# A change to a kernel

A Trainium2 kernel in raw Bass. Each change is traced through the code before it is run; then its result is given, and at the end why.

## The inputs

From the reference program:

~~~python
kernel_name = 'mk_gnn_resnorm_d1_gnn_r32_26100f'
_drawn_inputs = setup_inputs
def setup_inputs(seed: int=0):
    np.random.seed(seed)
    _w = jnp.asarray
    def _rec_inputs():
        import jax
        import jax.numpy as jnp
        _gk = jax.random.key(seed)
        x = -0.000202 + 1 * jax.random.normal(jax.random.fold_in(_gk, 1), (3125, 64), jnp.float32)
        _s = jax.random.randint(jax.random.fold_in(_gk, 2), (50000,), 0, 3125, jnp.int32)
        _d = jax.random.randint(jax.random.fold_in(_gk, 3), (50000,), 0, 3125, jnp.int32)
        _loop = jnp.arange(3125, dtype=jnp.int32)
        src = jnp.concatenate([_s, _d, _loop])
        dst = jnp.concatenate([_d, _s, _loop])
        _o = jnp.argsort(dst, stable=True)
        src = src[_o]
        dst = dst[_o]
        edge_attr_32 = -5.16925e-05 + 1.00005 * jax.random.normal(jax.random.fold_in(_gk, 12), (103125, 32), jnp.float32)
        return (x, src, dst, edge_attr_32)
    x, src, dst, edge_attr_32 = _rec_inputs()
    def _L0_gnn_setup():
        import jax, jax.numpy as jnp
        import numpy as np
        N_NODES = 3125
        N_EDGES = 100000
        EDGE_OUT = 32
        HID = 128
        NODE_OUT = 64
        N_GRAPHS = 16
        key = jax.random.key(seed)
        ks = jax.random.split(key, 9)
        x = jax.random.normal(ks[0], (N_NODES, 64), dtype=jnp.float32)
        edge_index = jax.random.randint(ks[1], (2, N_EDGES), 0, N_NODES, dtype=jnp.int64)
        edge_attr = jax.random.normal(ks[2], (N_EDGES, EDGE_OUT), dtype=jnp.float32)
        u = jax.random.normal(ks[3], (N_GRAPHS, 1), dtype=jnp.float32)
        batch = jnp.sort(jax.random.randint(ks[4], (N_NODES,), 0, N_GRAPHS, dtype=jnp.int64))
        d_in = 3 * EDGE_OUT + 1
        W1 = jax.random.normal(ks[5], (d_in, HID), dtype=jnp.float32) / np.sqrt(d_in)
        b1 = jnp.zeros((HID,), dtype=jnp.float32)
        W2 = jax.random.normal(ks[6], (HID, NODE_OUT), dtype=jnp.float32) / np.sqrt(HID)
        b2 = jnp.zeros((NODE_OUT,), dtype=jnp.float32)
        return {'x': x, 'edge_index': edge_index, 'edge_attr': edge_attr, 'u': u, 'batch': batch, 'W1': W1, 'b1': b1, 'W2': W2, 'b2': b2}
    _L0_gnn_all = _L0_gnn_setup()
    _L0_gnn_in = {k: v for k, v in _L0_gnn_all.items() if k in ('u', 'W1', 'b1', 'W2', 'b2')}
    del _L0_gnn_all
    return {'x': x, 'src': src, 'dst': dst, 'edge_attr_32': edge_attr_32, 'L0_gnn_u': _L0_gnn_in['u'], 'L0_gnn_W1': _L0_gnn_in['W1'], 'L0_gnn_b1': _L0_gnn_in['b1'], 'L0_gnn_W2': _L0_gnn_in['W2'], 'L0_gnn_b2': _L0_gnn_in['b2']}
def setup_inputs(seed=0):
    import zlib
    import numpy as np
    out = dict(_drawn_inputs(seed))
    spreads = {'L0_gnn_b1': (0.0, 0.278), 'L0_gnn_b2': (0.0, 0.1)}
    factors = {'L0_gnn_u': 2.897}
    for name, (base, spread) in spreads.items():
        noise = np.random.default_rng([zlib.crc32(name.encode()), seed]).standard_normal(out[name].shape)
        drawn = base * np.exp(spread * noise) if base else spread * noise
        out[name] = jnp.asarray(drawn.astype(out[name].dtype))
    for name, factor in factors.items():
        out[name] = (out[name] * factor).astype(out[name].dtype)
    return out
~~~

## The kernel

This version passes the check below. Parts that the changes do not touch are left out, as marked.

~~~python
import concourse.bass as bass
from concourse import mybir
from contextlib import ExitStack
F32 = mybir.dt.float32
BF16 = mybir.dt.bfloat16
F16 = mybir.dt.float16
I32 = mybir.dt.int32
U32 = mybir.dt.uint32
ALU = mybir.AluOpType
ACT = mybir.ActivationFunctionType
AX = mybir.AxisListType
P = 128
N_NODES = 3125
N_EDGES = 103125
FE = 32
FN = 64
FR = 2 * FE
HID = 128
LO = 33
HI = P - LO
BT = 8
GB = 10
HALF = GB // 2
GT = GB * BT
N_GROUPS = N_EDGES // (P * GT)
N_BATCH = N_GROUPS * GB
MAIN = N_GROUPS * GT
REST = N_EDGES - P * MAIN
REST_T = REST // P
TAIL = REST - P * REST_T
# ... lines 31 to 37 stand in the diff
NODE_J = N_NODES // NODE_P
CHUNK = 134
FMAX = 3.4028234663852886e38
ROUND = 12582912.0
EPS = 1e-5
RING_J = 5
FIRST_GROUP = [sum(PARTS[:s]) for s in range(NP_ + 1)]
M = [PARTS[s] * GT + (RT if s == NP_ - 1 else 0) for s in range(NP_)]
CHUNKS = []
for _m in M:
    _n = -(-_m // CHUNK)
    _step = -(-_m // _n)
# ... lines 50 to 64 stand in the diff
    ends_d = [nc.dram_tensor(f"ends_{s}", [HI * LO], F32, kind="Internal").ap() for s in range(NP_)]
    counts_d = [nc.dram_tensor(f"counts_{s}", [HI * LO], F32, kind="Internal").ap() for s in range(NP_)]
    def by_partition(a):
        return a.rearrange("(p n) -> p n", p=NODE_P)
    with ExitStack() as ctx:
        def sb(name, shape, dt=F32):
            return ctx.enter_context(nc.sbuf_tensor(name, shape, dt))
        def bank(name, dt=F32):
            return ctx.enter_context(nc.psum_tensor(name, [P, 512 if dt == F32 else 1024], dt))
        def sem(name):
            return ctx.enter_context(nc.semaphore(name))
# ... lines 76 to 81 left out
        row_f = sb("row_f", [P, 1])
# ... lines 83 to 86 left out
        before = sb("before", [P, P], BF16)
# ... lines 88 to 104 left out
        runs = sb("runs", [P, 2, LO, SLOT])
# ... lines 106 to 111 left out
        place = sb("place", [P, GB, BT], U32)
# ... lines 113 to 115 left out
        has_n = sb("has_n", [NODE_P, NP_, NODE_J])
        cap_n = sb("cap_n", [NODE_P, NP_, NODE_J])
# ... lines 118 to 120 left out
        at_n = sb("at_n", [NODE_P, NP_, NODE_J], U32)
        head_p = sb("head_p", [NODE_P, RING_J, P], BF16)
        head_c = sb("head_c", [NODE_P, RING_J, MMAX], BF16)
        same = sb("same", [P, MMAX])
        cap = sb("cap", [P, MMAX])
# ... lines 126 to 131 stand in the diff
        xs = sb("xs", [P, 2, CHUNK, FE])
        rs = sb("rs", [P, 2, CHUNK, FR])
        last = sb("last", [P, FR])
# ... lines 135 to 139 left out
        carry = sb("carry", [P, FR])
        mended = sb("mended", [P, NP_, FR])
        got = sb("got", [NODE_P, 2, NODE_J, FR])
        feat = sb("feat", [NODE_P, NODE_J, 3 * FE])
        cnt_all = sb("cnt_all", [NODE_P, NODE_J])
        cnt_1 = sb("cnt_1", [NODE_P, NODE_J])
        inv = sb("inv", [NODE_P, NODE_J])
        has_all = sb("has_all", [NODE_P, NODE_J])
# ... lines 148 to 150 left out
        b1_s = sb("b1_s", [HID, 1])
        bias1 = sb("bias1", [HID, 1])
        w2_s = sb("w2_s", [HID, FN])
        b2_s = sb("b2_s", [1, FN])
# ... lines 155 to 160 stand in the diff
        y = rs[0:NODE_P, 0, 0:NODE_J, :]
        sq = rs[0:NODE_P, 0, NODE_J:2 * NODE_J, :]
        o_s = rs[0:NODE_P, 0, 2 * NODE_J:3 * NODE_J, :]
        mean = sb("mean", [NODE_P, NODE_J])
        var = sb("var", [NODE_P, NODE_J])
        std = sb("std", [NODE_P, NODE_J])
        rstd = sb("rstd", [NODE_P, NODE_J])
        hot_tp = [bank(f"hot_tp{k}", BF16) for k in range(2)]
        match = [bank(f"match{k}") for k in range(2)]
        steps_p = bank("steps_p")
        entry_p = bank("entry_p")
        hist_p = bank("hist_p")
        misc_p = bank("misc_p")
# ... lines 174 to 196 left out
        picked_ready = sem("picked_ready")
# ... lines 198 to 209 left out
        rs_out = [sem(f"rs_out{k}") for k in range(2)]
# ... lines 211 to 213 left out
        carry_tr = sem("carry_tr")
        carry_ready = sem("carry_ready")
        mend_in = sem("mend_in")
# ... lines 217 to 222 stand in the diff
        ft_p = sem("ft_p")
        ft_ready = sem("ft_ready")
        h_p = sem("h_p")
        h_ready = sem("h_ready")
# ... lines 227 to 232 stand in the diff
            return [p for p in PLAN if p[0] == kind]
        def batches(s):
            return FIRST_GROUP[s] * GB, FIRST_GROUP[s + 1] * GB, s == NP_ - 1
        class Steps:
            def __init__(self):
                self.n = 0
            def inc(self, ins):
                ins.then_inc(dve_step, 1)
                self.n = self.n + 1
            def wait(self, eng):
                eng.wait_ge(dve_step, self.n)
        block = ctx.enter_context(nc.Block())
        @block.sync
        def _(sp):
            sp.dma_start(key_i[:, 0:MAIN], src[0:P * MAIN].rearrange("(p t) -> p t", p=P)).then_inc(key_loaded, 16)
            sp.dma_start(key_i[:, MAIN:MAIN + REST_T],
                         src[P * MAIN:N_EDGES - TAIL].rearrange("(p t) -> p t", p=P)).then_inc(key_loaded, 16)
            sp.wait_ge(made, 1)
# ... lines 251 to 253 left out
            def load_rows(g):
                for h in range(2):
                    if not (isinstance(g, int) and g == 0):
                        sp.wait_ge(scattered, g * GB - GB + HALF * h + HALF)
# ... lines 258 to 266 left out
            sp.dma_start(b2_s[:, :], b2.rearrange("(a n) -> a n", a=1)).then_inc(w_loaded, 16)
            sp.dma_start(x_s[:, :, :].rearrange("p a b -> p (a b)"),
                         x.rearrange("(p j) f -> p (j f)", p=NODE_P)).then_inc(x_loaded, 16)
            def load_chunk(s, c):
                k = FIRST_CHUNK[s] + c
                if c == 0:
                    sp.wait_ge(scattered, batches(s)[1] + (s == NP_ - 1))
                    if s == NP_ - 1:
                        sp.wait_ge(pad_out, 16)
                if k >= 2:
                    sp.wait_ge(scanned, k - 1)
                a, b = CHUNKS[s][c]
                sp.dma_start(xs[:, k % 2, 0:b - a, :].rearrange("p a b -> p (a b)"),
                             sorted_d[s].rearrange("(p m) f -> p (m f)", p=P)[:, a * FE:b * FE]).then_inc(xs_in[k % 2], 16)
            for s in range(NP_):
# ... lines 282 to 287 left out
                if s == NP_ - 1:
                    sp.wait_ge(scattered, N_BATCH - GB + 1)
                    sp.dma_start(rows[:, 0, 0:REST_T, :].rearrange("p a b -> p (a b)"),
                                 edges[P * MAIN:N_EDGES - TAIL, :].rearrange("(p t) f -> p (t f)", p=P)).then_inc(rest_in, 16)
# ... lines 292 to 300 stand in the diff
            pool.iota(diff[:, :], pattern=[[1, P]], base=0, channel_multiplier=-1).then_inc(made, 1)
            pool.iota(ramp_i[:, :], pattern=[[1, 512]], base=0, channel_multiplier=0).then_inc(made, 1)
            pool.iota(row0[:, :], pattern=[[0, 1]], base=0, channel_multiplier=1).then_inc(made, 1)
            pool.iota(slot_i[:, :], pattern=[[0, LO], [1, SLOT]], base=0, channel_multiplier=0).then_inc(made, 1)
            def scatter_tile(s, slot, t, n, par):
                pool.indirect_dma_start(
                    out=sorted_d[s], out_offset=bass.IndirectOffsetOnAxis(ap=place[0:n, slot, t:t + 1], axis=0),
                    in_=rows[0:n, slot, t, :], in_offset=None).then_inc(scat[par], 16)
            def retire(b, par, only=None):
                pool.wait_ge(scat[par], (b - par) * (8 * BT) + 16 * BT if only is None else only)
                pool.sem_inc(scattered, 1)
            def scatter_group(s, g, at_start=False):
                for k in range(GB):
                    b = g * GB + k
                    pool.wait_ge(place_ready, b + 1)
                    if k % HALF == 0:
                        pool.wait_ge(rows_in[k // HALF], g * 16 + 16)
# ... lines 318 to 322 left out
            def mend_rows(s):
                k0, k1 = FIRST_CHUNK[s], FIRST_CHUNK[s + 1]
                pool.wait_ge(carry_ready, s + 1)
                for par in range(2):
                    n = len([k for k in range(k1) if k % 2 == par])
                    if n:
                        pool.wait_ge(rs_out[par], 16 * n)
# ... lines 330 to 336 stand in the diff
                    in_=mended[:, s, :], in_offset=None).then_inc(mend_out, 16)
            def fetch_nodes(s):
                pool.wait_ge(mend_out, 16 * (s + 1))
                if s >= 2:
                    pool.wait_ge(got_used, s - 1)
# ... lines 342 to 355 stand in the diff
                    pool.wait_ge(rest_in, 32)
                    for t in range(RT):
                        scatter_tile(NP_ - 1, 0, t, P if t < REST_T else TAIL, 0)
                    retire(N_BATCH - 1, 1)
# ... lines 360 to 367 stand in the diff
            def copy_batch(b, par, nt=BT):
                act.wait_ge(step_cnt, b + 1)
                if not (isinstance(b, int) and b < 2):
                    act.wait_ge(parts_ready, b - 1)
                nc.scalar.copy(steps[0:HI, par, :, 1:1 + nt],
                               steps_p[0:HI, 0:LO * BT].rearrange("p (l t) -> p l t", t=BT)[:, :, 0:nt]).then_inc(steps_ready, 1)
# ... lines 374 to 388 left out
            for step in PLAN:
                if step[0] == "count":
                    s = step[1]
                    act.wait_ge(table_ready, s + 1)
                    act.dma_start(ends_d[s].rearrange("(p n) -> p n", p=HI), ends[0:HI, :]).then_inc(table_out, 16)
                    act.dma_start(counts_d[s].rearrange("(p n) -> p n", p=HI), hist[0:HI, :]).then_inc(table_out, 16)
                elif step[0] == "load":
                    s = step[1]
                    act.wait_ge(table_out, 32 * (s + 1))
                    act.dma_start(end_n[:, s, :], by_partition(ends_d[s][0:N_NODES])).then_inc(table_in, 16)
                    act.dma_start(cnt_n[:, s, :], by_partition(counts_d[s][0:N_NODES])).then_inc(table_in, 16)
                elif step[0] == "place":
                    if not started:
                        started = True
                        copy_batch(0, 0)
                    def pair(b0, short_next=False):
# ... lines 405 to 412 stand in the diff
                    with act.Fori(first_b, last_b - 2 * short, 2) as b:
                        pair(b)
                    if short:
# ... lines 416 to 418 left out
                elif step[0] == "scan":
# ... lines 420 to 423 left out
                    act.dma_start(scanned_d[s].rearrange("(p m) f -> p (m f)", p=P)[:, a * FR:b * FR],
                                  rs[:, k % 2, 0:b - a, :].rearrange("p a b -> p (a b)")).then_inc(rs_out[k % 2], 16)
                elif step[0] == "carry" and step[1] == 0:
                    act.wait_ge(const_ready, 1)
                    act.dma_start(sorted_d[NP_ - 1][P * M[NP_ - 1] - PAD:P * M[NP_ - 1], :],
                                  ramp32[0:PAD, 0:FE]).then_inc(pad_out, 16)
# ... lines 430 to 444 stand in the diff
                pe.wait_ge(c_hot, a + 1)
                for t in range(nt):
                    ins = nc.tensor.matmul(hist_p[0:HI, 0:LO], hot_c[:, par, t, 0:HI], hot_c[:, par, t, HI:P],
# ... lines 448 to 484 left out
            for step in PLAN:
                if step[0] == "count":
                    s = step[1]
                    a0, a1, short = batches(s)
# ... lines 489 to 506 left out
                    if s == NP_ - 1:
                        pe.wait_ge(w_loaded, 96)
                        pe.wait_ge(table_ready, NP_)
                        nc.tensor.matmul(hist_p[:, 200:201], w1_u[:, :], u_s[:, :], start=True, stop=True).then_inc(bias_p, 1)
                        nc.tensor.matmul(hist_p[0:NODE_P, 128:128 + FN], one_row[:, 0:NODE_P], b2_s[:, :],
                                         start=True, stop=True).then_inc(bias_p, 1)
                elif step[0] == "place":
                    if not started:
                        started = True
                        turn_batch(0, 0)
                    def pair(b0, short_next=False):
# ... lines 518 to 525 stand in the diff
                    with pe.Fori(first_b, last_b - 2 * short, 2) as b:
                        pair(b)
                    if short:
# ... lines 529 to 543 left out
                elif step[0] == "carry":
# ... lines 545 to 551 left out
                    pe.wait_ge(carried_ready, s + 1)
                    nc.tensor.transpose(misc_p[:, 3 * P:3 * P + FR], carried[:, :], ident[0:FR, 0:FR]).then_inc(carry_tr, 1)
# ... lines 554 to 574 stand in the diff
                    nc.tensor.matmul(match[q % 2][:, 0:n], w1_s[:, :], ft[:, q % 2, 0:n],
                                     start=True, stop=True).then_inc(h_p, 1)
                if k >= 2:
                    q = k - 2
# ... lines 579 to 585 stand in the diff
                                               start=True, stop=True)
                    ins.then_inc(y_p, 1)
        @block.vector
        def _(dve):
# ... lines 590 to 596 left out
            def count_batch(a, par, nt=BT):
                if not (isinstance(a, int) and a < 2):
                    dve.wait_ge(c_used, a - 1)
                one_hots(hot_c[:, par, :, :], a * BT, nt).then_inc(c_hot, 1)
            def hot_batch(b, par, nt=BT):
                if not (isinstance(b, int) and b < 2):
                    dve.wait_ge(hot_tr, b - 1)
                    dve.wait_ge(picked_ready, b - 1)
                one_hots(hot[:, par, :, :], b * BT, nt).then_inc(hot_ready, 1)
            BSTEPS = 4
            def place_batch(b, par, slot, n0, nt=BT, nxt=BT, ring_used=True):
                dve.wait_ge(steps_ready, b + 1)
                dve.wait_ge(dve_step, n0)
                v.tensor_copy(steps[0:HI, par, :, 0], runs[0:HI, 1 - par, :, SLOT - 1]).then_inc(dve_step, 1)
                dve.wait_ge(dve_step, n0 + 1)
                flat = lambda a: a[0:HI, par, :, :].rearrange("p a b -> p (a b)")
                v.tensor_tensor_scan(flat(runs), keep[0:HI, :], flat(steps), 0.0, ALU.mult, ALU.add).then_inc(dve_step, 1)
                dve.wait_ge(dve_step, n0 + 2)
                if not (isinstance(b, int) and b < 2):
                    dve.wait_ge(entry_ready, b - 1)
                v.tensor_copy(flat(part1), flat(runs)).then_inc(dve_step, 1)
                dve.wait_ge(dve_step, n0 + 3)
                v.tensor_tensor(flat(part2), flat(runs), flat(part1), ALU.subtract).then_inc(parts_ready, 1)
                if nxt:
                    hot_batch(b + 1, 1 - par, nxt)
                dve.wait_ge(entry_ready, b + 1)
                v.tensor_tensor(picked[:, 0:nt, :], entry_p[:, 0:nt * LO].rearrange("p (t l) -> p t l", l=LO),
                                hot[:, par, 0:nt, HI:P], ALU.mult).then_inc(picked_ready, 1)
                dve.wait_ge(picked_ready, b + 1)
                v.tensor_reduce(base[:, 0:nt], picked[:, 0:nt, :], AX.X, ALU.add).then_inc(dve_step, 1)
                dve.wait_ge(dve_step, n0 + 4)
                dve.wait_ge(rank_ready, b * 2 + 2)
                if ring_used:
                    dve.wait_ge(scattered, b - GB + 1)
                v.tensor_tensor(place[:, slot, 0:nt], base[:, 0:nt], rank[:, par, 0:nt], ALU.add).then_inc(place_ready, 1)
# ... lines 632 to 644 left out
            v.memset(runs[:, :, :, :], 0.0)
# ... lines 646 to 651 stand in the diff
            st.wait(dve)
            st.inc(v.tensor_scalar(hi_f[:, :], key_f[:, :], 1.0 / LO, 0.5 / LO - 0.5, ALU.mult, ALU.add))
            st.wait(dve)
            st.inc(v.tensor_scalar(hi_f[:, :], hi_f[:, :], ROUND, ROUND, ALU.add, ALU.subtract))
            st.wait(dve)
            v.tensor_copy(hi_b[:, :], hi_f[:, :])
            st.inc(v.scalar_tensor_tensor(lo_b[:, :], hi_f[:, :], -float(LO), key_f[:, :], ALU.mult, ALU.add))
            st.wait(dve)
            started = False
            rings = 0
            for step in PLAN:
                if step[0] == "count":
                    s = step[1]
                    a0, a1, short = batches(s)
# ... lines 666 to 680 left out
                    st.wait(dve)
                    st.inc(v.tensor_tensor_scan(incl[0:HI, :], ones_lo[0:HI, :], hist[0:HI, :], 0.0, ALU.mult, ALU.add))
                    st.wait(dve)
                    st.inc(v.tensor_copy(tot1[0:HI, :], incl[0:HI, LO - 1:LO]))
                    st.wait(dve)
                    v.tensor_tensor(tot2[0:HI, :], incl[0:HI, LO - 1:LO], tot1[0:HI, :], ALU.subtract).then_inc(hist_read, 1)
                    dve.wait_ge(offs_ready, s + 1)
                    st.inc(v.tensor_scalar(ends[0:HI, :], incl[0:HI, :], hist_p[0:HI, 64:65], None, ALU.add))
                    st.wait(dve)
                    v.tensor_tensor(starts[0:HI, s, :], ends[0:HI, :], hist[0:HI, :], ALU.subtract).then_inc(table_ready, 1)
                    dve.wait_ge(table_ready, s + 1)
                elif step[0] == "place":
# ... lines 693 to 725 stand in the diff
                elif step[0] == "heads":
# ... lines 727 to 732 left out
                    st.wait(dve)
                    st.inc(v.tensor_scalar(hp_n[:, :], beg_n[:, :], 1.0 / M[s], 0.5 / M[s] - 0.5, ALU.mult, ALU.add))
                    st.inc(v.tensor_scalar(cap_n[:, s, :], has_n[:, s, :], 2.0, 1.0, ALU.mult, ALU.subtract))
                    st.wait(dve)
                    st.inc(v.tensor_scalar(hp_n[:, :], hp_n[:, :], ROUND, ROUND, ALU.add, ALU.subtract))
                    st.inc(v.tensor_scalar(cap_n[:, s, :], cap_n[:, s, :], FMAX, None, ALU.mult))
                    st.wait(dve)
                    st.inc(v.scalar_tensor_tensor(hc_n[:, :], hp_n[:, :], -float(M[s]), beg_n[:, :], ALU.mult, ALU.add))
                    st.wait(dve)
                    st.inc(v.scalar_tensor_tensor(hp_n[:, :], has_n[:, s, :], -2.0 * P, hp_n[:, :], ALU.mult, ALU.add))
                    st.wait(dve)
                    st.inc(v.tensor_scalar(hp_n[:, :], hp_n[:, :], 2.0 * P, None, ALU.add))
                    st.wait(dve)
# ... lines 746 to 759 left out
                    st.wait(dve)
# ... lines 761 to 763 left out
                    st.wait(dve)
                    st.inc(v.tensor_reduce(first[:, :], far[:, 1:m], AX.X, ALU.min))
                    st.inc(v.tensor_scalar(cap[:, 0:m], same[:, 0:m], 2.0, 1.0, ALU.mult, ALU.subtract))
                    st.wait(dve)
                    st.inc(v.tensor_scalar(cap[:, 0:m], cap[:, 0:m], FMAX, None, ALU.mult))
# ... lines 769 to 775 stand in the diff
                    st.wait(dve)
                    st.inc(v.tensor_scalar(mend_at[:, s:s + 1], mend_f[:, :], -1.0, None, ALU.add))
                    st.wait(dve)
                elif step[0] == "scan":
# ... lines 780 to 784 left out
                    if k >= 2:
                        dve.wait_ge(rs_out[k % 2], 16 * (k // 2))
# ... lines 787 to 797 left out
                elif step[0] == "carry":
# ... lines 799 to 807 left out
                    st.wait(dve)
                    mx = slice(FE, FR)
                    for t in (link_a, link_b):
                        st.inc(v.tensor_scalar(t[mx, :], t[mx, :], 2.0, 1.0, ALU.mult, ALU.subtract))
                        st.wait(dve)
                        st.inc(v.tensor_scalar(t[mx, :], t[mx, :], FMAX, None, ALU.mult))
                        st.wait(dve)
# ... lines 815 to 818 left out
                    st.wait(dve)
# ... lines 820 to 822 left out
                    v.tensor_copy(carry[:, :], misc_p[:, 3 * P:3 * P + FR]).then_inc(carry_ready, 1)
                elif step[0] == "mend":
# ... lines 825 to 827 left out
                    v.tensor_tensor(mended[:, s, 0:FE], mended[:, s, 0:FE], carry[:, 0:FE], ALU.add)
                    v.tensor_tensor(mended[:, s, FE:FR], mended[:, s, FE:FR], carry[:, FE:FR], ALU.max).then_inc(mend_done, 1)
                elif step[0] == "fetched":
                    s = step[1]
                    dve.wait_ge(fetch_in, 16 * NODE_J * (s + 1))
                    shape = [NODE_P, NODE_J, FE]
                    g = got[:, s % 2, :, :]
                    a_sum, a_max = feat[:, :, 0:FE], feat[:, :, FE:2 * FE]
                    m_sum = a_sum if s == 0 else g[:, :, 0:FE]
                    m_max = a_max if s == 0 else g[:, :, FE:FR]
                    ins = v.tensor_tensor(m_sum, g[:, :, 0:FE], has_n[:, s, :].unsqueeze(2).to_broadcast(shape), ALU.mult)
# ... lines 839 to 841 left out
                    if s:
                        st.inc(ins)
                        st.wait(dve)
                        v.tensor_tensor(a_sum, a_sum, m_sum, ALU.add)
                        ins = v.tensor_tensor(a_max, a_max, m_max, ALU.max)
# ... lines 847 to 902 stand in the diff
    import concourse.bacc as _bacc
# ... lines 904 to 915 left out
~~~

## The check

Each version is built for the chip and then run in the instruction-level simulator with its race detector on. The run must end, and the outputs must be finite and agree with the reference within bounds. A version can fail by a data race, a semaphore race, a deadlock, NaN or inf, wrong values, a read of memory that it has not written, or a refusal by the build. The simulator fills memory that was never written with NaN and refuses most reads of bytes that still belong to an earlier tile. The race detector takes semaphore waits and drains, with what follows from them, as order. Queue order serves between TensorE's matmuls and transposes, except in the row-tile case below; on another engine it does not order a compute instruction's write after an earlier compute instruction's read, whatever the distance. It also counts as data races, when nothing orders them, two engines on one PSUM bank and 32-partition quadrant, reads included; two matmuls from different row tiles of one tiling mode into one bank and quadrant; and two Pool instructions in which different Q7 cores both read or both write the same 16 partitions, the cores being counted from each operand's start partition. A wait on an engine's compute instruction covers its earlier compute instructions. Most reads of SBUF or PSUM bytes last written under another tensor's name are refused, padding included.

## Change 1, to the kernel above

~~~diff
--- before.py
+++ after.py
@@ -31,7 +31,7 @@
 RT = REST_T + (TAIL > 0)
 TILES = MAIN + RT
 PAD = P * RT - REST
-PARTS = [1, 5, 4]
+PARTS = [2, 5, 3]
 NP_ = len(PARTS)
 SLOT = BT + 1
 NODE_P = 125
@@ -50,15 +50,18 @@
     CHUNKS.append([(c * _step, min((c + 1) * _step, _m)) for c in range(_n)])
 FIRST_CHUNK = [sum(len(c) for c in CHUNKS[:s]) for s in range(NP_ + 1)]
 MMAX = max(M)
-PLAN = [("count", 0), ("place", 0, 1), ("count", 1), ("load", 0), ("place", 1, 2),
-        ("heads", 0), ("scan", 0, 0), ("carry", 0), ("place", 2, 3), ("mend", 0),
-        ("load", 1), ("place", 3, 4), ("fetched", 0), ("count", 2), ("place", 4, 6), ("place", 6, 7),
-        ("heads", 1), ("scan", 1, 0), ("scan", 1, 1), ("scan", 1, 2), ("carry", 1),
-        ("place", 7, 8), ("load", 2), ("place", 8, 9), ("mend", 1), ("place", 9, 10), ("rest",), ("fetched", 1),
-        ("heads", 2), ("scan", 2, 0), ("scan", 2, 1), ("scan", 2, 2), ("carry", 2), ("mend", 2), ("fetched", 2)]
-POOL_PLAN = [("scatter", 0, 1), ("scatter", 1, 2), ("mend", 0), ("scatter", 2, 3), ("fetch", 0),
-             ("scatter", 3, 6), ("scatter", 6, 8), ("mend", 1), ("scatter", 8, 9), ("fetch", 1),
-             ("scatter", 9, 10), ("rest",), ("mend", 2), ("fetch", 2)]
+PLAN = [("count", 0), ("place", 0, 10), ("count", 1), ("load", 0), ("place", 10, 15),
+        ("heads", 0), ("scan", 0, 0), ("scan", 0, 1), ("carry", 0), ("place", 15, 20), ("mend", 0),
+        ("load", 1), ("place", 20, 30), ("count", 2), ("place", 30, 35), ("place", 35, 40),
+        ("heads", 1), ("scan", 1, 0), ("place", 40, 42), ("scan", 1, 1), ("place", 42, 45),
+        ("scan", 1, 2), ("carry", 1), ("place", 45, 46), ("load", 2), ("place", 46, 47), ("mend", 1),
+        ("place", 47, 50), ("rest",), ("heads", 2), ("scan", 2, 0), ("fetched", 0), ("scan", 2, 1), ("carry", 2),
+        ("fetched", 1), ("mend", 2)]
+POOL_PLAN = [("scatter", 0, 2), ("scatter", 2, 3), ("mend", 0), ("scatter", 3, 4), ("put", 0),
+             ("scatter", 4, 7), ("scatter", 7, 9), ("mend", 1), ("scatter", 9, 10),
+             ("rest",), ("put", 1), ("fetch", 0), ("fetch", 1), ("mend", 2), ("put", 2), ("fetch", 2)]
+for _s, _c in enumerate(CHUNKS):
+    assert [p[2] for p in PLAN if p[:2] == ("scan", _s)] == list(range(len(_c)))
 def gnn_kernel(nc, x, src, edges, u, w1, b1, w2, b2, out):
     sorted_d = [nc.dram_tensor(f"sorted_{s}", [P * M[s], FE], F32, kind="Internal").ap() for s in range(NP_)]
     scanned_d = [nc.dram_tensor(f"scanned_{s}", [P * M[s], FR], F32, kind="Internal").ap() for s in range(NP_)]
@@ -126,6 +129,7 @@
         far = sb("far", [P, MMAX])
         first = sb("first", [P, 1])
         mend_f = sb("mend_f", [P, 1])
+        limit = sb("limit", [P, NP_])
         mend_at = sb("mend_at", [P, NP_], U32)
         whole = sb("whole", [P, 1])
         links = sb("links", [P, 2, FR], BF16)
@@ -155,6 +159,7 @@
         one_row = sb("one_row", [1, P])
         x_s = sb("x_s", [NODE_P, NODE_J, FN])
         COLS = 4 * NODE_P
+        NB = -(-NODE_J // 4)
         blocks = [(j, min(j + 4, NODE_J)) for j in range(0, NODE_J, 4)]
         ft = xs[:, :, :, :].rearrange("p a b c -> p (a b c)")[0:3 * FE, 0:2 * COLS].rearrange("p (a b) -> p a b", a=2)
         ht = xs[:, :, :, :].rearrange("p a b c -> p (a b c)")[:, 2 * COLS:4 * COLS].rearrange("p (a b) -> p a b", a=2)
@@ -217,6 +222,7 @@
         mend_done = sem("mend_done")
         mend_out = sem("mend_out")
         fetch_in = sem("fetch_in")
+        fetch_last = [sem(f"fetch_last{k}") for k in range(len(range(0, NODE_J, 4)))]
         got_used = sem("got_used")
         bias_p = sem("bias_p")
         feat_ready = sem("feat_ready")
@@ -227,6 +233,8 @@
         y_p = sem("y_p")
         var_ready = sem("var_ready")
         std_ready = sem("std_ready")
+        centred = sem("centred")
+        sq_ready = sem("sq_ready")
         o_ready = sem("o_ready")
         out_done = sem("out_done")
         def runs_of(kind):
@@ -292,9 +300,12 @@
                     sp.dma_start(rows[0:TAIL, 0, REST_T, :], edges[N_EDGES - TAIL:N_EDGES, :]).then_inc(rest_in, 16)
                 for c in range(len(CHUNKS[s])):
                     load_chunk(s, c)
-            sp.wait_ge(o_ready, 1)
-            sp.dma_start(out.rearrange("(p j) f -> p (j f)", p=NODE_P), o_s.rearrange("p a b -> p (a b)")).then_inc(out_done, 16)
-            sp.wait_ge(out_done, 16)
+            cuts = [0, NB - 2, NB]
+            for k in range(2):
+                a, b = blocks[cuts[k]][0], blocks[cuts[k + 1] - 1][1]
+                sp.wait_ge(o_ready, cuts[k + 1])
+                sp.dma_start(out.rearrange("(p j) f -> p j f", p=NODE_P)[:, a:b, :], o_s[:, a:b, :]).then_inc(out_done, 16)
+            sp.wait_ge(out_done, 32)
         @block.gpsimd
         def _(pool):
             pool.memset(key_i[:, TILES - 1:TILES], N_NODES).then_inc(made, 1)
@@ -330,7 +341,7 @@
                 pool.indirect_dma_start(
                     out=mended[:, s, :], out_offset=None, in_=scanned_d[s],
                     in_offset=bass.IndirectOffsetOnAxis(ap=mend_at[:, s:s + 1], axis=0)).then_inc(mend_in, 16)
-            def unmend_rows(s):
+            def put_rows(s):
                 pool.wait_ge(mend_done, s + 1)
                 pool.indirect_dma_start(
                     out=scanned_d[s], out_offset=bass.IndirectOffsetOnAxis(ap=mend_at[:, s:s + 1], axis=0),
@@ -342,14 +353,15 @@
                 for j in range(NODE_J):
                     pool.indirect_dma_start(
                         out=got[:, s % 2, j, :], out_offset=None, in_=scanned_d[s],
-                        in_offset=bass.IndirectOffsetOnAxis(ap=at_n[:, s, j:j + 1], axis=0)).then_inc(fetch_in, 16)
+                        in_offset=bass.IndirectOffsetOnAxis(ap=at_n[:, s, j:j + 1], axis=0)).then_inc(
+                            fetch_last[j // 4] if s == NP_ - 1 else fetch_in, 16)
             for step in POOL_PLAN:
                 if step[0] == "scatter":
                     part = max(s for s in range(NP_) if FIRST_GROUP[s] <= step[1])
                     if step[1] == 0:
                         scatter_group(part, 0, at_start=True)
-                    else:
-                        with pool.Fori(step[1], step[2]) as g:
+                    if step[2] > 1:
+                        with pool.Fori(max(step[1], 1), step[2]) as g:
                             scatter_group(part, g)
                 elif step[0] == "rest":
                     pool.wait_ge(place_ready, N_BATCH + 1)
@@ -360,8 +372,9 @@
                     retire(N_BATCH, 0, only=(N_BATCH // 2) * 16 * BT + 16 * RT)
                 elif step[0] == "mend":
                     mend_rows(step[1])
+                elif step[0] == "put":
+                    put_rows(step[1])
                 elif step[0] == "fetch":
-                    unmend_rows(step[1])
                     fetch_nodes(step[1])
         @block.scalar
         def _(act):
@@ -405,8 +418,8 @@
                         for par in range(2):
                             rank_batch(b0 + par, par)
                             copy_batch(b0 + par + 1, 1 - par, RT if short_next and par else BT)
-                    first_b, last_b = step[1] * GB, step[2] * GB
-                    if step[1] == 0:
+                    first_b, last_b = 2 * step[1], 2 * step[2]
+                    if first_b == 0:
                         pair(0)
                         first_b = 2
                     short = last_b == N_BATCH
@@ -430,15 +443,30 @@
             act.wait_ge(bias_p, 1)
             nc.scalar.activation(bias1[:, :], hist_p[:, 200:201], ACT.Identity, bias=b1_s[:, 0:1]).then_inc(h_ready, 1)
             act.wait_ge(h_ready, 1)
-            for k, (a, b) in enumerate(blocks):
-                act.wait_ge(h_p, k + 1)
-                if k >= 2:
-                    act.wait_ge(y_p, k - 1)
-                n = (b - a) * NODE_P
-                nc.scalar.activation(ht[:, k % 2, 0:n], match[k % 2][:, 0:n], ACT.Relu,
-                                     bias=bias1[:, 0:1]).then_inc(h_ready, 1)
-            act.wait_ge(var_ready, 1)
-            nc.scalar.activation(std[:, :], var[:, :], ACT.Sqrt).then_inc(std_ready, 1)
+            for k in range(NB + 3):
+                if k < NB:
+                    a, b = blocks[k]
+                    n = (b - a) * NODE_P
+                    act.wait_ge(ft_p, k + 1)
+                    if k >= 2:
+                        act.wait_ge(h_p, k - 1)
+                    nc.scalar.copy(ft[:, k % 2, 0:n], [misc_p, hist_p][k % 2][0:3 * FE, 0:n]).then_inc(ft_ready, 1)
+                if 0 <= k - 1 < NB:
+                    q = k - 1
+                    n = (blocks[q][1] - blocks[q][0]) * NODE_P
+                    act.wait_ge(h_p, q + 1)
+                    if q >= 2:
+                        act.wait_ge(y_p, q - 1)
+                    nc.scalar.activation(ht[:, q % 2, 0:n], match[q % 2][:, 0:n], ACT.Relu,
+                                         bias=bias1[:, 0:1]).then_inc(h_ready, 1)
+                if 0 <= k - 2 < NB:
+                    a, b = blocks[k - 2]
+                    act.wait_ge(centred, k - 1)
+                    nc.scalar.activation(sq[:, a:b, :], y[:, a:b, :], ACT.Square).then_inc(sq_ready, 1)
+                if 0 <= k - 3 < NB:
+                    a, b = blocks[k - 3]
+                    act.wait_ge(var_ready, k - 2)
+                    nc.scalar.activation(std[:, a:b], var[:, a:b], ACT.Sqrt).then_inc(std_ready, 1)
         @block.tensor
         def _(pe):
             def count_batch(a, par, nt, first, final):
@@ -518,8 +546,8 @@
                         for par in range(2):
                             match_batch(b0 + par, par)
                             turn_batch(b0 + par + 1, 1 - par, RT if short_next and par else BT)
-                    first_b, last_b = step[1] * GB, step[2] * GB
-                    if step[1] == 0:
+                    first_b, last_b = 2 * step[1], 2 * step[2]
+                    if first_b == 0:
                         pair(0)
                         first_b = 2
                     short = last_b == N_BATCH
@@ -554,21 +582,19 @@
             pe.wait_ge(carry_ready, NP_)
             pe.wait_ge(h_ready, 1)
             y_banks = [steps_p, entry_p]
-            for k in range(len(blocks) + 2):
-                if k < len(blocks):
+            for k in range(NB + 2):
+                if k < NB:
                     a, b = blocks[k]
-                    if k == 0:
-                        pe.wait_ge(feat_ready, 1)
+                    pe.wait_ge(feat_ready, k + 1)
                     if k >= 2:
                         pe.wait_ge(ft_ready, k - 1)
                     for j in range(a, b):
                         ins = nc.tensor.transpose([misc_p, hist_p][k % 2][0:3 * FE, (j - a) * NODE_P:(j - a + 1) * NODE_P],
                                                   feat[:, j, :], ident[0:NODE_P, 0:NODE_P])
                     ins.then_inc(ft_p, 1)
-                if 1 <= k <= len(blocks):
+                if 1 <= k <= NB:
                     q = k - 1
-                    a, b = blocks[q]
-                    n = (b - a) * NODE_P
+                    n = (blocks[q][1] - blocks[q][0]) * NODE_P
                     pe.wait_ge(ft_ready, q + 1)
                     if q >= 2:
                         pe.wait_ge(h_ready, q)
@@ -579,7 +605,7 @@
                     a, b = blocks[q]
                     pe.wait_ge(h_ready, q + 2)
                     if q >= 2:
-                        pe.wait_ge(picked_ready, N_BATCH + 1 + q - 1)
+                        pe.wait_ge(centred, q - 1)
                     for j in range(a, b):
                         ins = nc.tensor.matmul(y_banks[q % 2][0:NODE_P, (j - a) * FN:(j - a + 1) * FN],
                                                ht[:, q % 2, (j - a) * NODE_P:(j - a + 1) * NODE_P], w2_s[:, :],
@@ -646,6 +672,12 @@
             st.inc(v.memset(cnt_all[:, :], 0.0))
             st.wait(dve)
             v.tensor_scalar(before[:, :], before[:, :], -4.0, None, ALU.add).then_inc(const_ready, 1)
+            for s in range(NP_):
+                if s < NP_ - 1:
+                    v.memset(limit[:, s:s + 1], float(M[s]))
+            st.inc(v.tensor_scalar(limit[:, NP_ - 1:NP_], row_f[:, :], float(P - 1), -float(PAD), ALU.is_equal, ALU.mult))
+            st.wait(dve)
+            st.inc(v.tensor_scalar(limit[:, NP_ - 1:NP_], limit[:, NP_ - 1:NP_], float(M[NP_ - 1]), None, ALU.add))
             dve.wait_ge(key_loaded, 32)
             dve.wait_ge(key_tail, 16)
             st.inc(v.tensor_copy(key_f[:, :], key_i[:, :]))
@@ -693,33 +725,34 @@
                     if not started:
                         started = True
                         hot_batch(0, 0)
-                    g_first, g_last = step[1], step[2]
-                    if g_first in FIRST_GROUP:
-                        st.inc(v.tensor_copy(runs[0:HI, 1, :, SLOT - 1], starts[0:HI, FIRST_GROUP.index(g_first), :]))
-                    n_base = st.n
-                    if g_first == 0:
-                        for b in range(2):
-                            place_batch(b, b, b, n_base + BSTEPS * b, ring_used=False)
-                        with dve.Fori(1, HALF) as k:
-                            for par in range(2):
-                                place_batch(k * 2 + par, par, k * 2 + par, k * (2 * BSTEPS) + (n_base + BSTEPS * par),
-                                            ring_used=False)
-                        g_first = 1
-                        n_base += GB * BSTEPS
-                    short = g_last == N_GROUPS
-                    if g_first < g_last:
-                        assert not short or g_last - g_first == 1
-                        with dve.Fori(g_first, g_last) as g:
-                            with dve.Fori(0, HALF - short) as k:
-                                for par in range(2):
-                                    place_batch(g * GB + k * 2 + par, par, k * 2 + par,
-                                                g * (GB * BSTEPS) + k * (2 * BSTEPS) + (n_base + BSTEPS * (par - g_first * GB)))
-                        if short:
-                            for par in range(2):
-                                k = GB - 2 + par
-                                place_batch(N_BATCH - GB + k, par, k, n_base + BSTEPS * k, nxt=RT if par else BT)
-                        n_base += (g_last - g_first) * GB * BSTEPS
-                    st.n = n_base
+                    q, q_last = step[1], step[2]
+                    if q % HALF == 0 and q // HALF in FIRST_GROUP:
+                        st.inc(v.tensor_copy(runs[0:HI, 1, :, SLOT - 1], starts[0:HI, FIRST_GROUP.index(q // HALF), :]))
+                    def place_pair(g, k, n0, short_next=False):
+                        for par in range(2):
+                            place_batch(g * GB + k * 2 + par, par, k * 2 + par, n0 + BSTEPS * par,
+                                        nxt=RT if short_next and par else BT, ring_used=not (isinstance(g, int) and g == 0))
+                    if q == 0:
+                        place_pair(0, 0, st.n)
+                        q, st.n = 1, st.n + 2 * BSTEPS
+                    short = q_last == N_BATCH // 2
+                    q_loops = q_last - short
+                    while q < q_loops:
+                        g, k = q // HALF, q % HALF
+                        if k == 0 and q_loops - q >= HALF:
+                            n = (q_loops - q) // HALF
+                            with dve.Fori(g, g + n) as gg:
+                                with dve.Fori(0, HALF) as kk:
+                                    place_pair(gg, kk, gg * (2 * HALF * BSTEPS) + kk * (2 * BSTEPS) + (st.n - g * 2 * HALF * BSTEPS))
+                            n *= HALF
+                        else:
+                            n = min(HALF - k, q_loops - q)
+                            with dve.Fori(k, k + n) as kk:
+                                place_pair(g, kk, kk * (2 * BSTEPS) + (st.n - k * 2 * BSTEPS))
+                        q, st.n = q + n, st.n + 2 * BSTEPS * n
+                    if short:
+                        place_pair(N_GROUPS - 1, HALF - 1, st.n, short_next=True)
+                        st.n += 2 * BSTEPS
                 elif step[0] == "rest":
                     place_batch(N_BATCH, 0, 0, st.n, RT, 0)
                     st.n += BSTEPS
@@ -769,7 +802,7 @@
                     st.inc(v.tensor_scalar(whole[:, :], first[:, :], 0.5, None, ALU.is_gt))
                     st.inc(v.tensor_scalar(mend_f[:, :], first[:, :], float(MMAX), None, ALU.add))
                     st.wait(dve)
-                    st.inc(v.tensor_scalar(mend_f[:, :], mend_f[:, :], float(m), None, ALU.min))
+                    st.inc(v.tensor_tensor(mend_f[:, :], mend_f[:, :], limit[:, s:s + 1], ALU.min))
                     st.inc(v.tensor_tensor(links[:, 1, :], links[:, 0, :], whole[:, 0:1].to_broadcast([P, FR]), ALU.mult))
                     st.wait(dve)
                     st.inc(v.scalar_tensor_tensor(mend_f[:, :], row_f[:, :], float(m), mend_f[:, :], ALU.mult, ALU.add))
@@ -847,56 +880,60 @@
                     ins.then_inc(got_used, 1)
                     dve.wait_ge(got_used, s + 1)
                     if s == NP_ - 2:
+                        st.inc(v.tensor_scalar(cnt_1[:, :], cnt_all[:, :], 1.0, None, ALU.max))
+                        st.inc(v.tensor_scalar(has_all[:, :], cnt_all[:, :], 1.0, None, ALU.min))
+                        st.wait(dve)
+                        st.inc(v.reciprocal(inv[:, :], cnt_1[:, :]))
+                        for par in range(2):
+                            dve.wait_ge(rs_out[par], 16 * len([k for k in range(FIRST_CHUNK[-1]) if k % 2 == par]))
                         dve.wait_ge(bias_p, 2)
                         dve.wait_ge(x_loaded, 16)
                         st.inc(v.tensor_tensor(x_s[:, :, :], x_s[:, :, :],
                                                hist_p[0:NODE_P, 128:128 + FN].unsqueeze(1).to_broadcast([NODE_P, NODE_J, FN]),
                                                ALU.add))
-            shape = [NODE_P, NODE_J, FE]
-            st.inc(v.tensor_scalar(cnt_1[:, :], cnt_all[:, :], 1.0, None, ALU.max))
-            st.inc(v.tensor_scalar(has_all[:, :], cnt_all[:, :], 1.0, None, ALU.min))
-            st.wait(dve)
-            st.inc(v.reciprocal(inv[:, :], cnt_1[:, :]))
-            st.wait(dve)
-            st.inc(v.tensor_tensor(feat[:, :, 2 * FE:3 * FE], feat[:, :, 0:FE], inv[:, :].unsqueeze(2).to_broadcast(shape), ALU.mult))
-            v.tensor_tensor(feat[:, :, FE:2 * FE], feat[:, :, FE:2 * FE], has_all[:, :].unsqueeze(2).to_broadcast(shape),
-                            ALU.mult).then_inc(feat_ready, 1)
-            y_banks = [steps_p, entry_p]
-            for par in range(2):
-                dve.wait_ge(rs_out[par], 16 * len([k for k in range(FIRST_CHUNK[-1]) if k % 2 == par]))
-            def add_block(q):
-                a, b = blocks[q]
-                dve.wait_ge(y_p, q + 1)
-                v.tensor_tensor(y[:, a:b, :], x_s[:, a:b, :],
-                                y_banks[q % 2][0:NODE_P, 0:(b - a) * FN].rearrange("p (a b) -> p a b", b=FN),
-                                ALU.add).then_inc(picked_ready, 1)
-            for k, (a, b) in enumerate(blocks):
-                n = (b - a) * NODE_P
-                dve.wait_ge(ft_p, k + 1)
-                if k >= 2:
-                    dve.wait_ge(h_p, k - 1)
-                v.tensor_copy(ft[:, k % 2, 0:n], [misc_p, hist_p][k % 2][0:3 * FE, 0:n]).then_inc(ft_ready, 1)
-                if k >= 2:
-                    add_block(k - 2)
-            for q in range(len(blocks) - 2, len(blocks)):
-                add_block(q)
-            dve.wait_ge(picked_ready, N_BATCH + 1 + len(blocks))
-            full_shape = [NODE_P, NODE_J, FN]
-            st.inc(v.tensor_reduce(mean[:, :], y, AX.X, ALU.add))
-            st.wait(dve)
-            st.inc(v.tensor_scalar(mean[:, :], mean[:, :], 1.0 / FN, None, ALU.mult))
-            st.wait(dve)
-            st.inc(v.tensor_tensor(y, y, mean[:, :].unsqueeze(2).to_broadcast(full_shape), ALU.subtract))
-            st.wait(dve)
-            st.inc(v.tensor_tensor(sq, y, y, ALU.mult))
-            st.wait(dve)
-            st.inc(v.tensor_reduce(var[:, :], sq, AX.X, ALU.add))
-            st.wait(dve)
-            v.tensor_scalar(var[:, :], var[:, :], 1.0 / FN, EPS, ALU.mult, ALU.add).then_inc(var_ready, 1)
-            dve.wait_ge(std_ready, 1)
-            st.inc(v.reciprocal(rstd[:, :], std[:, :]))
-            st.wait(dve)
-            v.tensor_tensor(o_s, y, rstd[:, :].unsqueeze(2).to_broadcast(full_shape), ALU.mult).then_inc(o_ready, 1)
+            for k in range(NB + 4):
+                if k < NB:
+                    a, b = blocks[k]
+                    sh = [NODE_P, b - a, FE]
+                    s = NP_ - 1
+                    g = got[:, s % 2, a:b, :]
+                    wide = lambda t: t[:, a:b].unsqueeze(2).to_broadcast(sh)
+                    dve.wait_ge(fetch_last[k], 16 * (b - a))
+                    st.inc(v.tensor_tensor(g[:, :, 0:FE], g[:, :, 0:FE], wide(has_n[:, s, :]), ALU.mult))
+                    st.inc(v.tensor_tensor(g[:, :, FE:FR], g[:, :, FE:FR], wide(cap_n[:, s, :]), ALU.min))
+                    st.wait(dve)
+                    st.inc(v.tensor_tensor(feat[:, a:b, 0:FE], feat[:, a:b, 0:FE], g[:, :, 0:FE], ALU.add))
+                    st.inc(v.tensor_tensor(feat[:, a:b, FE:2 * FE], feat[:, a:b, FE:2 * FE], g[:, :, FE:FR], ALU.max))
+                    st.wait(dve)
+                    v.tensor_tensor(feat[:, a:b, 2 * FE:3 * FE], feat[:, a:b, 0:FE], wide(inv), ALU.mult)
+                    v.tensor_tensor(feat[:, a:b, FE:2 * FE], feat[:, a:b, FE:2 * FE], wide(has_all), ALU.mult).then_inc(feat_ready, 1)
+                if 0 <= k - 2 < NB:
+                    q = k - 2
+                    a, b = blocks[q]
+                    dve.wait_ge(y_p, q + 1)
+                    st.inc(v.tensor_tensor(y[:, a:b, :], x_s[:, a:b, :],
+                                           [steps_p, entry_p][q % 2][0:NODE_P, 0:(b - a) * FN].rearrange("p (a b) -> p a b", b=FN),
+                                           ALU.add))
+                    st.wait(dve)
+                    st.inc(v.tensor_reduce(mean[:, a:b], y[:, a:b, :], AX.X, ALU.add))
+                    st.wait(dve)
+                    v.scalar_tensor_tensor(y[:, a:b, :], mean[:, a:b].unsqueeze(2).to_broadcast([NODE_P, b - a, FN]), -1.0 / FN,
+                                           y[:, a:b, :], ALU.mult, ALU.add).then_inc(centred, 1)
+                if 0 <= k - 3 < NB:
+                    a, b = blocks[k - 3]
+                    dve.wait_ge(sq_ready, k - 2)
+                    st.inc(v.tensor_reduce(var[:, a:b], sq[:, a:b, :], AX.X, ALU.add))
+                    st.wait(dve)
+                    v.tensor_scalar(var[:, a:b], var[:, a:b], 1.0 / FN, EPS, ALU.mult, ALU.add).then_inc(var_ready, 1)
+                if 0 <= k - 4 < NB:
+                    q = k - 4
+                    a, b = blocks[q]
+                    dve.wait_ge(std_ready, q + 1)
+                    st.inc(v.reciprocal(rstd[:, a:b], std[:, a:b]))
+                    dve.wait_ge(centred, q + 1)
+                    st.wait(dve)
+                    v.tensor_tensor(o_s[:, a:b, :], y[:, a:b, :], rstd[:, a:b].unsqueeze(2).to_broadcast([NODE_P, b - a, FN]),
+                                    ALU.mult).then_inc(o_ready, 1)
 _INS = ["x", "src", "edge_attr_32", "L0_gnn_u", "L0_gnn_W1", "L0_gnn_b1", "L0_gnn_W2", "L0_gnn_b2"]
 def kernel(**inputs):
     import numpy as _np
~~~

### Trace

1. The diff, hunk by hunk.
 - `PARTS` becomes [2, 5, 3]; the derived `M`, `CHUNKS` and `FIRST_GROUP` change.
 - `PLAN` counts in batch pairs. `POOL_PLAN` splits `put` from `fetch` and moves both.
 - New tile `limit` [128, 3], constant `NB`, and semaphores `fetch_last{k}`, `centred`, `sq_ready`.
 - The output is stored by two DMAs.
 - `unmend_rows` becomes `put_rows`; `fetch_nodes` increments `fetch_last[j // 4]` only for the last part. The first scatter group is peeled when `step[1] == 0`.
 - ACT takes over the `ft` copies, squares and per-block square roots. PE waits per block on `feat_ready` and `centred`.
 - DVE gets `limit`, a new place loop, `mend_f` clipped by `limit`, and a blockwise tail.

2. Sizes. N_EDGES // 10240 = 10 groups, MAIN = 800, REST = 725, REST_T = 5, TAIL = 85, RT = 6, PAD = 43. M = [160, 400, 246]. With CHUNK 134 the chunks number 2, 3 and 2, so FIRST_CHUNK = [0, 2, 5, 7]. The plan scans (0,0),(0,1); (1,0),(1,1),(1,2); (2,0),(2,1), so the new assert holds. MMAX was 400 and stays 400. `limit` adds 12 bytes per partition, so space closes.

3. Place loop. For ("place", 0, 10), pair 0 is done statically. Then q = 1, k = 1, and n = min(4, 9) gives kk in 1..4 with g = 0 and `ring_used` False. At q = 5, g = 1, one full nested group reaches 10. `n0` at kk = 1 is st.n, and each pair adds 8, equal to 2*BSTEPS. Nested: gg*40 + kk*8 + (st.n - 40g) starts at st.n. The last step (47, 50) has short = 1: pairs 47 and 48 loop as kk = 2, 3, then pair 49 is static with RT as next. The part starts are at pairs 10 and 35, which are divisible by 5 and lie in FIRST_GROUP = [0, 2, 7, 10]. The counts agree.

4. Does the ring deadlock? Batch b waits for `scattered` >= b - 9. The tail retire `retire(N_BATCH - 1, 1)` after the rest tiles indicates that retirement lags by one batch. Before ("scan", 0, 0), DVE places up to batch 29, which needs 20 retired; pool has reached group 2 by ("scatter", 2, 3). Before pool's ("mend", 1), group 8 is scattered, giving 89 retired. DVE's batches 90 to 93 need at most 84. DVE's carry 1 stands before ("place", 45, 46), so pool's wait on `carry_ready` is met. Chunk k = 4 needs `scanned` >= 3, which scan (1,0) gives. The SP row loads are partly left out; the printed lines show no cycle.

5. `limit`. Columns 0 and 1 hold M; column 2 holds 246, minus 43 on row 127. `mend_f` = row*m + min(...), less one, stays at or below P*M - 1. All three columns are written before the first heads step, which is ordered by later `st.wait` calls. This closes.

6. The blockwise tail. `ft` on ACT waits `ft_p` >= k+1, and from k = 2 `h_p` >= k-1, so slot k % 2 is free. PE rewrites bank k % 2 after `ft_ready` >= k-1, i.e. after ACT's copy of block k-2. PE rewrites a y bank after `centred` >= q-1, which follows DVE's read of block q-2. `sq` is written after `centred` >= k-1 for block k-2, and `var` is computed after `sq_ready` >= k-2 for block k-3. The `y` tile overlays `rs` slot 0; the `rs_out` waits over all 7 chunks now stand in ("fetched", 1), after scan (2,1) and ahead of every tail write. `hist_p` columns 128 up are read for `x_s` before DVE raises `feat_ready` for block 1, so PE's transposes into that bank follow. The tail closes on these lines. The store cuts are 0..4 and 5..6 of NB = 7, with waits 5 and 7, which match the seven `o_ready` increments.

7. The fetches. NODE_J = 25. `fetch_nodes(s)` waits `mend_out` >= 16*(s+1), waits `got_used` only `if s >= 2`, then issues 25 gathers. For s = 0 and s = 1 both use `fetch_in`, since only s == NP_ - 1 takes `fetch_last`. DVE's ("fetched", 0) waits `fetch_in` >= 16*25*1 = 400 and then reads `got[:, 0]`.

8. Question: can increments of fetch 1 arrive before that wait for 400 is met? In the kernel before the change, `unmend_rows(1)` stood inside the fetch step and waited `mend_done` >= 2. DVE's ("mend", 1) came after its ("fetched", 0), so no gather of part 1 could be issued until the wait for 400 had passed.

9. After the change `POOL_PLAN` runs ("put", 1), ("fetch", 0), ("fetch", 1). The wait on `mend_done` >= 2 is now in put 1, ahead of fetch 0. DVE's ("mend", 1) now precedes ("fetched", 0), so it supplies no order either. Between the two fetches the only wait is `mend_out` >= 32, which concerns puts issued earlier and may already be satisfied. So 50 gathers, 800 counts in all, can be in flight on one semaphore.

10. Does the shared gpsimd queue order them? The Trainium skill page on DMA says that the 16 engines finish independently, that nothing orders DMAs across them, and that two DMAs in flight sharing one semaphore let early completions of the later fill the earlier one's count. For instance, 399 increments of fetch 0 and one of fetch 1 make 400 while a piece of `got[:, 0, 24, :]` has not landed. The wait can be met by different increments, and the multiply by `has_n` then also reads unordered `got` bytes.

11. Does DVE arrive late enough to hide this? ("fetched", 0) follows scan (2,0), but that scan needs part 2's scatter and not the fetches. DVE has no earlier wait on `fetch_in`, so no happens-before edge closes the gap. For ("fetched", 1) the target is 800, the full total of that semaphore, and is unambiguous. The last part's per-block `fetch_last` semaphores carry 64 (or 16 for the last block) each and are also unambiguous.

12. Weighing. The place loop, chunks, `limit` and tail close on their lines. The fault is the wait for 400 on `fetch_in` while fetch 1 is unordered with it. It is structural, present on every schedule under the detector's view, with the data race on `got` as its consequence. The forecast is a semaphore race at ("fetched", 0).

Verdict before the run: it fails with a semaphore race (chance of passing: 8 in 100).

### Result

The version failed with a semaphore race.

~~~text
SemaphoreRace: DVE (I-7951) waits for semaphore $149 fetch_in >= 400, which can be met by Pool (I-2330) (incremented it to 16), Pool (I-2333) (incremented it to 32), Pool (I-2336) (incremented it to 48), Pool (I-2339) (incremented it to 64), Pool (I-2342) (incremented it to 80), Pool (I-2345) (incremented it to 96), Pool (I-2348) (incremented it to 112), Pool (I-2351) (incremented it to 128), Pool (I-2354) (incremented it to 144), Pool (I-2357) (incremented it to 160), Pool (I-2360) (incremented it to 176), Pool (I-2363) (incremented it to 192), Pool (I-2366) (incremented it to 208), Pool (I-2369) (incremented it to 224), Pool (I-2372) (incremented it to 240), Pool (I-2375) (incremented it to 256), Pool (I-2378) (incremented it to 272), Pool (I-2381) (incremented it to 288), Pool (I-2384) (incremented it to 304), Pool (I-2387) (incremented it to 320), Pool (I-2390) (incremented it to 336
~~~

## Trying a fix

Steps 8 to 10 found it: the message's `fetch_in >= 400` is 16*25 for part 0, and part 1's 25 gathers share the semaphore. The message is cut. Splitting it keeps the fetches overlapped. At `mend_out >= 16`, put 1 now precedes fetch 0; as a precaution put 1 also waits for put 0.

~~~diff
--- before.py
+++ after.py
@@ -222,5 +222,5 @@
         mend_done = sem("mend_done")
         mend_out = sem("mend_out")
-        fetch_in = sem("fetch_in")
+        fetch_in = [sem(f"fetch_in{k}") for k in range(NP_ - 1)]
         fetch_last = [sem(f"fetch_last{k}") for k in range(len(range(0, NODE_J, 4)))]
         got_used = sem("got_used")
@@ -343,4 +343,6 @@
                     in_offset=bass.IndirectOffsetOnAxis(ap=mend_at[:, s:s + 1], axis=0)).then_inc(mend_in, 16)
             def put_rows(s):
+                if s:
+                    pool.wait_ge(mend_out, 16 * s)
                 pool.wait_ge(mend_done, s + 1)
                 pool.indirect_dma_start(
@@ -355,5 +357,5 @@
                         out=got[:, s % 2, j, :], out_offset=None, in_=scanned_d[s],
                         in_offset=bass.IndirectOffsetOnAxis(ap=at_n[:, s, j:j + 1], axis=0)).then_inc(
-                            fetch_last[j // 4] if s == NP_ - 1 else fetch_in, 16)
+                            fetch_last[j // 4] if s == NP_ - 1 else fetch_in[s], 16)
             for step in POOL_PLAN:
                 if step[0] == "scatter":
@@ -863,5 +865,5 @@
                 elif step[0] == "fetched":
                     s = step[1]
-                    dve.wait_ge(fetch_in, 16 * NODE_J * (s + 1))
+                    dve.wait_ge(fetch_in[s], 16 * NODE_J)
                     shape = [NODE_P, NODE_J, FE]
                     g = got[:, s % 2, :, :]
~~~

Each 400 now counts exactly one part's 25 gathers, and fetch 2 already has `fetch_last`. Put 1 starts only after put 0's 16, so `mend_out >= 16` at fetch 0 is unambiguous; the added waits look back only, so they close no cycle. One more semaphore is needed. A left-out use of `fetch_in` is unlikely; a hidden fault in the rewritten tail or in the ring's order remains the main risk. Chance of passing: 82 in 100.

The patched version failed with a data race.

~~~text
PsumBankConflict: PSUM bank conflict (core 0): DVE READ(hist_p) and the earlier Activation READ(hist_p) both use PSUM bank 6, partitions 0-31, and nothing orders them: the earlier instruction is Activation instruction #1029 and engine DVE is only synchronized with Activation instructions through #1026. Two engines may not access one 2048-byte PSUM bank within the same 32-partition quadrant at the same time, reads included and whether or not their bytes overlap (here partitions 0-127 on Activation and 0-124 on DVE): the bank is one single-ported RAM per partition and the hardware does not arbitrate. On trn2 the NEFF runs to completion and NRT reports TRAINIUM_NC_ERROR_TYPE_PSUM_COLLISION (NRT_EXEC_COMPLETED_WITH_ERR, code 1004), a colliding read can return corrupted data and a colliding Activation or DVE write is mostly dropped; measured for every pairing of a PE write, an Activation read or write and a DVE read or write in one block, clean across quadrants and across banks. Order the two with a semaphore wait, or put them on different banks. (neuron-cc's scheduler fences such pairs, 
~~~

### A second try, on top of the first

The semaphore race is gone, and a fault it hid now shows. The message (cut at its end) names bank 6: DVE's read on partitions 0-124 matches `hist_p[0:NODE_P, 128:128 + FN]` in the `x_s` add, Activation's on 0-127 matches `hist_p[:, 200:201]` for `bias1`. The bytes differ, but the bank is one. DVE waits for `bias_p` 2, which PE raises. Change 1 moved ("fetched", 1) from before ("heads", 2) to after ("carry", 2). Formerly the later part 2 scans put DVE's add before ACT's read at the end of its plan; now ACT may already be past its plan, and nothing orders the reads. DVE must wait for the `bias1` read, whose completion is `h_ready` 1. PE's transposes into `hist_p` for block 1 already wait for that and for `feat_ready` 2, which follows the add.

~~~diff
--- before.py
+++ after.py
@@ -890,4 +890,5 @@
                             dve.wait_ge(rs_out[par], 16 * len([k for k in range(FIRST_CHUNK[-1]) if k % 2 == par]))
                         dve.wait_ge(bias_p, 2)
+                        dve.wait_ge(h_ready, 1)
                         dve.wait_ge(x_loaded, 16)
                         st.inc(v.tensor_tensor(x_s[:, :, :], x_s[:, :, :],
~~~

The first `h_ready` increment is the `bias1` read itself, and later ones come from the same engine afterwards, so the wait is unambiguous and orders the two reads. ACT reaches it after its last plan step, which on the printed lines needs nothing from ("fetched", 1), so no cycle arises. Remaining risk: another hidden fault in the blockwise tail, whose bank waits recount cleanly. Chance of passing: 85 in 100.

The patched version passed the check.

The pass confirms the cause, and the second message shows that the split of `fetch_in` had already removed the first fault. The patch cures both faults in the simulator; it was not run on a chip. The `mend_out` hunk makes Pool wait at put 1 until put 0 has landed. Waiting for 32 at fetch 0 would serve too. The second try's account of the old order leans on ACT's lines in the scan step, which are left out.

## Why change 1 failed

A wait for at least a count does not prove that the DMAs it is meant for have landed when increments of other DMAs, ordered neither after the wait nor after the increments that it is meant to count, can fill the count. The rule comes from the message, and the Trainium skill page on DMA supports it: engines finish independently, and a later DMA's completions can fill an earlier one's count. Before the change, the wait for `mend_done` inside fetch 1 kept part 1's gathers behind the wait for part 0. A chip could read stale `got` (not run).

The second rule is the bank rule of the check: reads by two engines in one PSUM bank and quadrant need an order even where their bytes differ. Before the change, the part 2 scans stood between DVE's add and the end of ACT's plan and likely supplied it; ACT's waits there are left out.

The trace in hindsight. Steps 8 to 10 decided it, by the real cause.

Step 6 is false: "The tail closes on these lines". It checks PE's transposes against DVE's read of `hist_p` but leaves out ACT's `bias1` activation, and the second run failed on that pair of reads. Step 12's "tail close on their lines" repeats this.

Step 9 looks at `mend_out` only between the two fetches. It passes over the wait for 16 at fetch 0, which now stands behind put 1; no run reported it.

The other counts hold on recount. Step 4 leans partly on left-out lines, as it says. The first message bears out step 11: DVE's late arrival does not help.

To carry over. When a reordering puts two batches of DMAs on a shared semaphore back to back, check that the second batch's increments are still ordered after the wait for the first batch's total, or after the first batch's own increments.
